# A change to a kernel

A Trainium2 kernel in raw Bass. Each change is traced through the code before it is run; then its result is given, and at the end why.

## The inputs

From the reference program:

~~~python
kernel_name = 'mk_conv_seq_d2_conv_nchw512_r4_6c5825'
~~~

The reference program's inputs, by name, type and shape:

~~~text
x: float32 [32, 128, 32, 32]
L0_conv_gn_w: float32 [128]
L0_conv_gn_b: float32 [128]
L0_conv_qkv_w: float32 [384, 128]
L0_conv_qkv_b: float32 [384]
L0_conv_proj_w: float32 [128, 128]
L0_conv_proj_b: float32 [128]
L1_conv_Wq: float32 [16, 128]
L1_conv_bq: float32 [16]
L1_conv_Wk: float32 [16, 128]
L1_conv_bk: float32 [16]
L1_conv_Wv: float32 [128, 128]
L1_conv_bv: float32 [128]
L1_conv_gamma: float32 [1]
~~~

## The kernel

This version passes the check below.

~~~python
from contextlib import ExitStack
import math
import concourse.bass as bass
from concourse import mybir
F32 = mybir.dt.float32
F16 = mybir.dt.float16
ALU = mybir.AluOpType
ACT = mybir.ActivationFunctionType
AX = mybir.AxisListType
IMAGES = 32
C = 128
N = 1024
HALF = 512
TILES = N // C
PER_HALF = TILES // 2
CQK = C // 8
GROUP = C // 32
EPS = 1e-5
W_UP = 64.0
P_UP = 4096.0
BN = 6
RING = 4
VW = C + 2
GN_STEPS = 7
ROOT_STEPS = 4
K_SIDE, Q_SIDE = 1, 0
PARTS = (K_SIDE, K_SIDE, Q_SIDE, Q_SIDE)
TURNED = (slice(0, C), slice(C, 2 * C))
X_BUFS = 3
PAIRED = 2
SWING, ATTEND, ADD = (1, 0), 3, 4
FIRST_SLOT = -16
SETUP_QK, SETUP_V, SETUP_FOLD, SETUP_QK1, SET_UP = -8, -5, -2, 1, 3
BIASED = -6
def start0(n):
    return n * TILES // 2 if n < PAIRED else (n - PAIRED // 2) * TILES
def start1(n):
    early = start0(PAIRED) + 1 + n * TILES
    return early if n < IMAGES - PAIRED else start1(IMAGES - PAIRED - 1) + TILES + (n - IMAGES + PAIRED) * TILES // 2
LAST_SLOT = start1(IMAGES - 1) + TILES // 2 + ADD
class Tile:
    def __init__(self, layer, n, t, lane, slot):
        self.layer, self.n, self.t, self.lane, self.slot = layer, n, t, lane, slot
        self.p = n % 2
def tiles_of_lane(lane):
    tiles = []
    for layer, start, paired in ((0, start0, range(PAIRED)), (1, start1, range(IMAGES - PAIRED, IMAGES))):
        for n in range(IMAGES):
            for t in range(TILES):
                if n in paired and t % 2 == lane:
                    tiles.append(Tile(layer, n, t, lane, start(n) + t // 2))
                elif n not in paired and layer == lane:
                    tiles.append(Tile(layer, n, t, lane, start(n) + t))
    tiles.sort(key=lambda tile: tile.slot)
    for i, tile in enumerate(tiles):
        tile.i = i
    return tiles
LANES = [tiles_of_lane(lane) for lane in range(2)]
TILE_AT = [{tile.slot: tile for tile in tiles} for tiles in LANES]
class Steps:
    def __init__(self, *parts, first={}):
        steps = [(offset(n) if callable(offset) else start0(n) + offset, n, part)
                 for n in range(IMAGES) for part, offset in enumerate(first.get(n, parts))]
        steps.sort(key=lambda step: step[0])
        self.number = {step[1:]: i + 1 for i, step in enumerate(steps)}
        self.slots = {}
        for slot, n, part in steps:
            self.slots.setdefault(slot, []).append((Image(n), part))
    def at(self, slot):
        return self.slots.get(slot, [])
    def count(self, n, part):
        return self.number[n, part]
class Image:
    def __init__(self, n):
        self.n, self.p = n, n % 2
    def at_least(self, n):
        return self.n >= n
LOADS = Steps(-16)
LOADS_LEFT = -11
STATS = Steps(-12, -11, first={1: (-11, -11), 2: (-9, -8)})
GN = Steps(-10, -9, first={2: (-8, -7)})
ROOT, H_FULL = Steps(-8, first={1: (-9,), 2: (-6,)}), Steps(-7, first={1: (-8,), 2: (-5,)})
H_HEAD, H_TAIL = Steps(-7, first={2: (-5,)}), Steps(-6, first={1: (-7,), 2: (-4,)})
X_BIAS = Steps(-5, first={0: (0,), 1: (1,), 2: (0,), 3: (-4,)})
QK = Steps(-5, -4, -3, 0, first={0: (-5, -4, -3, -2), 1: (-4, -3, -2, -1), 2: (-4, -3, -2, 0)})
QK_SPLIT = Steps(-4, -3, -2, 1, first={0: (-5, -4, -3, -2), 1: (-3, -2, -1, 0), 2: (-3, -2, -1, 1)})
H_TAIL_FIRST = -6
V_SLOTS = {0: (-1, 0), 1: (-1, 0)}
QK1_SLOTS = {0: (6, 7), 1: (8, 11), IMAGES - 1: (10, 11)}
V1_SLOTS = {0: (8, 11), 1: (9, 10), IMAGES - 1: (13, 14)}
V, QK1, V1 = (0, 1), (2, 3), (4, 5)
W = Steps(1, 2, 11, 15, 12, 14,
          first={n: V_SLOTS.get(n, (1, 2)) + QK1_SLOTS.get(n, (11, 15)) + V1_SLOTS.get(n, (12, 14))
                 for n in (0, 1, IMAGES - 1)})
QK1_COPY = Steps(12, 16, first={n: tuple(slot + 1 for slot in QK1_SLOTS[n]) for n in QK1_SLOTS})
X1_BIAS = Steps(15, first={0: (9,), IMAGES - 1: (12,)})
STORE = Steps(lambda n: start1(n) + 9, lambda n: start1(n) + 13,
              first={n: (lambda n: start1(n) + 6, lambda n: start1(n) + 8)
                     for n in range(IMAGES - PAIRED, IMAGES)})
def every_slot(body, first, end=LAST_SLOT + 1):
    for slot in range(first, end):
        body(slot)
def build(nc, x, gn_w, gn_b, qkv_w, qkv_b, proj_w, proj_b, Wq, bq, Wk, bk, Wv, bv, gamma, out):
    ctx = ExitStack()
    with ctx:
        def sb(name, shape, dt=F32):
            return ctx.enter_context(nc.sbuf_tensor(name, shape, dt))
        def ps(name, shape):
            return ctx.enter_context(nc.psum_tensor(name, shape, F32))
        def sem(name):
            return ctx.enter_context(nc.semaphore(name))
        x_img = x.rearrange("b c h w -> b c (h w)")
        out_img = out.rearrange("b c h w -> b c (h w)")
        ident = sb("ident", [C, C])
        group_mean = sb("group_mean", [C, C])
        w_qkv = sb("w_qkv", [C, 3, C])
        w_proj = sb("w_proj", [C, C])
        w_vproj_t = sb("w_proj_t", [C, C])
        w_head = sb("w_head", [C, 3, C], F16)
        w_tail = sb("w_tail", [C, 3, C], F16)
        w1_qk = sb("w1_qk", [2 * CQK, C])
        w1_qk_t = sb("w1_qk_t", [C, 2, C])
        w1_v = sb("w1_v", [C, C])
        w1_v_t = sb("w1_v_t", [C, C])
        gnw = sb("gnw", [C, 1])
        gnb = sb("gnb", [C, 1])
        b_q = sb("b_q", [C, 1])
        b_k = sb("b_k", [C, 1])
        b_v = sb("b_v", [C, 1])
        b_proj = sb("b_proj", [C, 1])
        bias0 = sb("bias0", [C, 1])
        b1_qk = sb("b1_qk", [C, 2])
        b1_masked = sb("b1_masked", [C, 2])
        masks = sb("masks", [C, 2])
        mask_parts = sb("mask_parts", [C, 4])
        b1_v = sb("b1_v", [C, 1])
        gam = sb("gam", [C, 1])
        gam_bv = sb("gam_bv", [C, 1])
        x_raw = sb("x_raw", [C, X_BUFS, N])
        xb = sb("xb", [C, 2, N])
        stats = sb("stats", [C, 2, BN])
        mv = sb("mv", [C, 2])
        minus_half = sb("minus_half", [C, 1])
        warm = sb("warm", [C, 1])
        gs = sb("gs", [C, 8])
        h32 = sb("h32", [C, N])
        h_head = sb("h_head", [C, 2, N], F16)
        h_tail = sb("h_tail", [C, 2, N], F16)
        qk32 = sb("qk32", [C, 2, 2, HALF])
        qk_head = sb("qk_head", [C, 2, 2, N], F16)
        qk_tail = sb("qk_tail", [C, 2, 2, N], F16)
        v_head = sb("v_head", [C, 2, TILES, VW], F16)
        v_tail = sb("v_tail", [C, 2, TILES, C], F16)
        x1 = sb("x1", [C, 2, N])
        x1b = sb("x1b", [C, 2, N])
        qk1 = sb("qk1", [C, 2, 3, HALF], F16)
        qk1_masked = sb("qk1_masked", [C, HALF], F16)
        v1_head = sb("v1_head", [C, 2, TILES, VW], F16)
        v1_tail = sb("v1_tail", [C, 2, TILES, C], F16)
        y = sb("y", [C, 2, HALF])
        prob = sb("prob", [C, 2, N])
        rows = [sb(f"rows{l}", [C, 2, 2, N], F16) for l in range(2)]
        nmax = [sb(f"nmax{l}", [C, TILES]) for l in range(2)]
        ebias = sb("ebias", [C, TILES])
        rinv = [sb(f"rinv{l}", [C, TILES]) for l in range(2)]
        normal = [sb(f"normal{l}", [C, C]) for l in range(2)]
        pt = [sb(f"pt{l}", [C, RING, 2 * TILES, C], F16) for l in range(2)]
        scores = [ps(f"scores{l}", [C, N]) for l in range(2)]
        mixed = [ps(f"mixed{l}", [C, HALF]) for l in range(2)]
        bank_t, bank_w = (ps(f"bank_{b}", [C, HALF]) for b in "tw")
        w_qkv_loaded = sem("w_qkv_loaded")
        w_loaded = sem("w_loaded")
        b_loaded = sem("b_loaded")
        b1_loaded = sem("b1_loaded")
        gn_loaded = sem("gn_loaded")
        waited = sem("waited")
        waited_dve = sem("waited_dve")
        waited_sp = sem("waited_sp")
        consts_made = sem("consts_made")
        setup_pe = sem("setup_pe")
        setup_dve = sem("setup_dve")
        x_loaded = [sem(f"x_loaded{b}") for b in range(X_BUFS)]
        y_stored = [sem(f"y_stored{h}") for h in range(2)]
        gn_dve = sem("gn_dve")
        gn_pe = sem("gn_pe")
        gn_root = sem("gn_root")
        h32_done = sem("h32_done")
        h_head_done = sem("h_head_done")
        h_tail_done = sem("h_tail_done")
        x_biased = sem("x_biased")
        qk_made = sem("qk_made")
        qk_out = sem("qk_out")
        qk_headed = sem("qk_headed")
        qk_tailed = sem("qk_tailed")
        v_headed = sem("v_headed")
        w_made = sem("w_made")
        w_tailed = sem("w_tailed")
        qk1_headed = sem("qk1_headed")
        qk1_copied = sem("qk1_copied")
        v1_headed = sem("v1_headed")
        x1_done = sem("x1_done")
        x1_biased = sem("x1_biased")
        y_done = sem("y_done")
        scored = [sem(f"scored{l}") for l in range(2)]
        maxed = [sem(f"maxed{l}") for l in range(2)]
        ebiased = sem("ebiased")
        exped = [sem(f"exped{l}") for l in range(2)]
        inverted = [sem(f"inverted{l}") for l in range(2)]
        normed = [sem(f"normed{l}") for l in range(2)]
        turned = [sem(f"turned{l}") for l in range(2)]
        row_headed = [sem(f"row_headed{l}") for l in range(2)]
        row_tailed = [sem(f"row_tailed{l}") for l in range(2)]
        swung = [[sem(f"swung{l}_{r}") for r in range(RING)] for l in range(2)]
        attended = [sem(f"attended{l}") for l in range(2)]
        block = ctx.enter_context(nc.Block())
        B_LOADS, B1_LOADS, W_LOADS = 6, 16, 4
        DVE_QK, DVE_B_Q, DVE_V, DVE_FOLD, DVE_BIAS, DVE_QK1, DVE_ALL = 4, 5, 7, 9, 10, 12, 20
        def swings(tile):
            return 16 * (tile.i // RING + 1)
        def qk_bank(im, j):
            if im.n == 0 and j in (1, 2):
                return scores[1][:, (j - 1) * HALF:j * HALF]
            return bank_t[:, :] if im.n else bank_w[:, :]
        def two_before(tile):
            return LANES[tile.lane][tile.i - 2] if tile.i >= 2 else None
        @block.sync
        def _(sp):
            col = lambda v: v.rearrange("(p a) -> p a", a=1)
            def load_x(im):
                if im.at_least(X_BUFS):
                    sp.wait_ge(x_biased, im.n - X_BUFS + 1)
                    sp.wait_ge(h32_done, im.n - X_BUFS + 1)
                    sp.wait_ge(h_head_done, im.n - X_BUFS + 1)
                sp.dma_start(x_raw[:, im.n % X_BUFS, :], x_img[im.n]).then_inc(x_loaded[im.n % X_BUFS], 16)
            def store_y(im, h):
                sp.wait_ge(y_done, im.n * TILES + PER_HALF * (h + 1))
                sp.dma_start(out_img[im.n, :, h * HALF:(h + 1) * HALF], y[:, h, :]).then_inc(y_stored[h], 16)
            def swing(tile):
                l, i = tile.lane, tile.i
                sp.wait_ge(row_tailed[l], i + 1)
                sp.sem_inc(waited_sp, 1)
                if i >= RING:
                    sp.wait_ge(attended[l], i - RING + 1)
                    sp.sem_inc(waited_sp, 1)
                sp.dma_start_transpose(pt[l][:, i % RING, :, :],
                                       rows[l][:, i % 2, :, :].rearrange("p s n -> p (s n)")
                                       ).then_inc(swung[l][i % RING], 16)
            def body(slot):
                for im, _ in LOADS.at(slot):
                    load_x(im)
                if tile := TILE_AT[0].get(slot - SWING[0]):
                    swing(tile)
                for im, h in STORE.at(slot):
                    store_y(im, h)
                if tile := TILE_AT[1].get(slot - SWING[1]):
                    swing(tile)
            load_x(Image(0))
            for j in range(3):
                sp.dma_start(w_qkv[:, j, :], qkv_w[j * C:(j + 1) * C, :]).then_inc(w_qkv_loaded, 16)
            load_x(Image(1))
            for dst, src in ((w_proj[:, :], proj_w), (w1_v[:, :], Wv), (w1_qk[0:CQK, :], Wq),
                             (w1_qk[CQK:2 * CQK, :], Wk)):
                sp.dma_start(dst, src).then_inc(w_loaded, 16)
            for h in range(2):
                for r in range(8):
                    src = bk if (r < 4) == (h == 0) else bq
                    sp.dma_start(b1_qk[r * CQK:(r + 1) * CQK, h:h + 1], col(src)).then_inc(b1_loaded, 16)
            every_slot(body, LOADS_LEFT)
            for h in range(2):
                sp.wait_ge(y_stored[h], 16 * IMAGES)
        @block.gpsimd
        def _(pool):
            nc.gpsimd.memset(ident[:, :], 0.0).then_inc(consts_made, 1)
            nc.gpsimd.memset(group_mean[:, :], 1.0 / GROUP).then_inc(consts_made, 1)
            pool.wait_ge(consts_made, 2)
            nc.gpsimd.affine_select(out=ident[:, :], in_=ident[:, :], compare_op=ALU.not_equal, fill=1.0,
                                    base=0, pattern=[[-1, C]], channel_multiplier=1).then_inc(consts_made, 1)
            gm = group_mean[:, :].rearrange("p (g e) -> p g e", e=GROUP)
            nc.gpsimd.affine_select(out=gm, in_=gm, compare_op=ALU.is_ge, fill=0.0, base=0,
                                    pattern=[[-GROUP, C // GROUP], [0, GROUP]],
                                    channel_multiplier=1).then_inc(consts_made, 1)
            nc.gpsimd.memset(minus_half[:, :], -0.5).then_inc(consts_made, 1)
            pool.wait_ge(consts_made, 5)
            nc.gpsimd.affine_select(out=gm, in_=gm, compare_op=ALU.is_ge, fill=0.0, base=GROUP - 1,
                                    pattern=[[GROUP, C // GROUP], [0, GROUP]],
                                    channel_multiplier=-1).then_inc(consts_made, 1)
            nc.gpsimd.memset(v_head[:, :, :, C:VW], 1.0).then_inc(consts_made, 1)
            nc.gpsimd.memset(v1_head[:, :, :, C:VW], 1.0).then_inc(consts_made, 1)
            def stand_apart():
                pool.sem_inc(waited, 1)
            def head_row0(tile):
                pool.wait_ge(exped[0], tile.i + 1)
                stand_apart()
                if early := two_before(tile):
                    pool.wait_ge(swung[0][early.i % RING], swings(early))
                    stand_apart()
                nc.gpsimd.tensor_scalar(rows[0][:, tile.i % 2, 0, :], prob[:, tile.i % 2, :], 1.0, 1.0, ALU.mult,
                                        ALU.mult).then_inc(row_headed[0], 1)
            def tail_row0(tile):
                pool.wait_ge(row_headed[0], tile.i + 1)
                nc.gpsimd.tensor_tensor(rows[0][:, tile.i % 2, 1, :], prob[:, tile.i % 2, :],
                                        rows[0][:, tile.i % 2, 0, :], ALU.subtract).then_inc(row_tailed[0], 1)
            def gn_root_out(im):
                s = im.n * ROOT_STEPS
                if im.n == 0:
                    pool.wait_ge(gn_loaded, 32)
                    stand_apart()
                if im.at_least(1):
                    pool.wait_ge(h_head_done, im.n)
                    stand_apart()
                pool.wait_ge(gn_dve, im.n * GN_STEPS + GN_STEPS)
                nc.gpsimd.tensor_tensor(gs[:, 3:4], gs[:, 6:7], minus_half[:, :],
                                        ALU.pow).then_inc(gn_root, 1)
                pool.wait_ge(gn_root, s + 1)
                nc.gpsimd.tensor_tensor(gs[:, 4:5], gs[:, 3:4], gnw[:, :], ALU.mult).then_inc(gn_root, 1)
                pool.wait_ge(gn_root, s + 2)
                nc.gpsimd.tensor_tensor(gs[:, 7:8], gs[:, 0:1], gs[:, 4:5], ALU.mult).then_inc(gn_root, 1)
                pool.wait_ge(gn_root, s + 3)
                nc.gpsimd.tensor_tensor(gs[:, 5:6], gnb[:, 0:1], gs[:, 7:8], ALU.subtract).then_inc(gn_root, 1)
            def h_full(im):
                pool.wait_ge(gn_root, im.n * ROOT_STEPS + ROOT_STEPS)
                stand_apart()
                nc.gpsimd.tensor_scalar(h32[:, :], x_raw[:, im.n % X_BUFS, :], gs[:, 4:5], gs[:, 5:6], ALU.mult,
                                        ALU.add).then_inc(h32_done, 1)
            def h_tail_out(im):
                pool.wait_ge(h_head_done, im.n + 1)
                pool.wait_ge(h32_done, im.n + 1)
                nc.gpsimd.tensor_tensor(h_tail[:, im.p, :], h32[:, :], h_head[:, im.p, :],
                                        ALU.subtract).then_inc(h_tail_done, 1)
            def x_bias(im):
                if im.n == 0:
                    pool.wait_ge(setup_dve, DVE_BIAS)
                if im.at_least(2):
                    pool.wait_ge(x1_done, im.n * TILES - TILES)
                    stand_apart()
                nc.gpsimd.tensor_scalar(xb[:, im.p, :], x_raw[:, im.n % X_BUFS, :], bias0[:, 0:1], 1.0, ALU.add,
                                        ALU.mult).then_inc(x_biased, 1)
            def x1_bias(im):
                pool.wait_ge(x1_done, im.n * TILES + TILES)
                stand_apart()
                if im.at_least(2):
                    pool.wait_ge(y_done, im.n * TILES - TILES)
                    stand_apart()
                nc.gpsimd.tensor_scalar(x1b[:, im.p, :], x1[:, im.p, :], gam_bv[:, 0:1], 1.0,
                                        ALU.add, ALU.mult).then_inc(x1_biased, 1)
            def qk_split(im, j):
                s, h = PARTS[j], j % 2
                part = (slice(None), im.p, s, slice(h * HALF, (h + 1) * HALF))
                pool.wait_ge(qk_out, QK.count(im.n, j))
                stand_apart()
                if im.n == 1 and j == 0:
                    pool.wait_ge(qk_tailed, 4)
                    stand_apart()
                nc.gpsimd.tensor_scalar(qk_head[part], qk32[:, s, h, :], 1.0, 1.0, ALU.mult,
                                        ALU.mult).then_inc(qk_headed, 1)
                pool.wait_ge(qk_headed, QK_SPLIT.count(im.n, j))
                nc.gpsimd.tensor_tensor(qk_tail[part], qk32[:, s, h, :], qk_head[part],
                                        ALU.subtract).then_inc(qk_tailed, 1)
            def body(slot):
                for im, _ in ROOT.at(slot):
                    gn_root_out(im)
                for im, _ in H_FULL.at(slot):
                    h_full(im)
                for im, _ in H_TAIL.at(slot):
                    if im.n:
                        h_tail_out(im)
                for im, _ in X1_BIAS.at(slot):
                    x1_bias(im)
                for im, _ in X_BIAS.at(slot):
                    x_bias(im)
                for im, j in QK_SPLIT.at(slot):
                    if im.n:
                        qk_split(im, j)
                if tile := TILE_AT[0].get(slot):
                    head_row0(tile)
                    tail_row0(tile)
            every_slot(body, FIRST_SLOT)
        @block.scalar
        def _(act):
            col = lambda v: v.rearrange("(p a) -> p a", a=1)
            def exponent0(tile):
                act.wait_ge(ebiased, tile.i + 1)
                if tile.i >= 2:
                    act.wait_ge(row_tailed[0], tile.i - 1)
                nc.scalar.activation(prob[:, tile.i % 2, :], scores[0][:, :], ACT.Exp,
                                     bias=ebias[:, tile.i % TILES:tile.i % TILES + 1], scale=1.0).then_inc(exped[0], 1)
            def exponent1(tile):
                act.wait_ge(maxed[1], tile.i + 1)
                nc.scalar.activation(scores[1][:, :], scores[1][:, :], ACT.Exp,
                                     bias=nmax[1][:, tile.i % TILES:tile.i % TILES + 1],
                                     scale=1.0).then_inc(exped[1], 1)
            def head_row1(tile):
                if early := two_before(tile):
                    act.wait_ge(swung[1][early.i % RING], swings(early))
                act.wait_ge(exped[1], tile.i + 1)
                nc.scalar.activation(rows[1][:, tile.i % 2, 0, :], scores[1][:, :], ACT.Copy,
                                     scale=P_UP).then_inc(row_headed[1], 1)
            def norm(tile):
                l = tile.lane
                act.wait_ge(inverted[l], tile.i + 1)
                nc.scalar.activation(normal[l][:, :], mixed[l][:, 0:C], ACT.Copy,
                                     scale=rinv[l][:, tile.i % TILES:tile.i % TILES + 1]).then_inc(normed[l], 1)
            def qk_copy_out(im, j):
                s, h = PARTS[j], j % 2
                act.wait_ge(qk_made, QK.count(im.n, j))
                if im.at_least(1):
                    act.wait_ge(qk_tailed, QK_SPLIT.count(im.n - 1, j))
                bias, scale = (b_q, C ** -0.5 / W_UP) if s == Q_SIDE else (b_k, 1.0 / W_UP)
                nc.scalar.activation(qk32[:, s, h, :], qk_bank(im, j), ACT.Identity, bias=bias[:, 0:1],
                                     scale=scale).then_inc(qk_out, 1)
            def qk1_mask_out(im, h):
                act.wait_ge(w_made, W.count(im.n, QK1[h]))
                nc.scalar.activation(qk1_masked[:, :], bank_w[:, :], ACT.Identity, bias=b1_masked[:, h:h + 1],
                                     scale=masks[:, h:h + 1]).then_inc(qk1_headed, 1)
            def qk1_copy(im, h):
                act.wait_ge(w_tailed, W.count(im.n, QK1[h]))
                queries, copy = ((slice(64, 128), slice(0, 64)), (slice(0, 64), slice(64, 128)))[h]
                nc.scalar.activation(qk1[copy, im.p, 2, :], qk1[queries, im.p, h, :],
                                     ACT.Copy).then_inc(qk1_copied, 1)
            def h_head_out(im):
                act.wait_ge(gn_root, im.n * ROOT_STEPS + ROOT_STEPS)
                if im.at_least(2):
                    act.wait_ge(w_made, W.count(im.n - 2, V[1]))
                nc.scalar.activation(h_head[:, im.p, :], x_raw[:, im.n % X_BUFS, :], ACT.Identity, bias=gs[:, 5:6],
                                     scale=gs[:, 4:5]).then_inc(h_head_done, 1)
            def v_head_out(im, h):
                act.wait_ge(w_made, W.count(im.n, V[h]))
                nc.scalar.activation(v_head[:, im.p, PER_HALF * h:PER_HALF * (h + 1), 0:C],
                                     bank_w[:, :].rearrange("p (t c) -> p t c", c=C), ACT.Copy,
                                     scale=1.0 / W_UP).then_inc(v_headed, 1)
            def v1_head_out(im, h):
                act.wait_ge(w_made, W.count(im.n, V1[h]))
                nc.scalar.activation(v1_head[:, im.p, PER_HALF * h:PER_HALF * (h + 1), 0:C],
                                     bank_w[:, :].rearrange("p (t c) -> p t c", c=C),
                                     ACT.Copy).then_inc(v1_headed, 1)
            def body(slot):
                for im, h in QK1_COPY.at(slot):
                    qk1_copy(im, h)
                if tile := TILE_AT[1].get(slot):
                    exponent1(tile)
                    head_row1(tile)
                if tile := TILE_AT[0].get(slot):
                    exponent0(tile)
                for im, part in W.at(slot):
                    if part in V:
                        v_head_out(im, part - V[0])
                    elif part in QK1:
                        qk1_mask_out(im, part - QK1[0])
                    else:
                        v1_head_out(im, part - V1[0])
                for im, j in QK.at(slot):
                    qk_copy_out(im, j)
                for im, _ in H_HEAD.at(slot):
                    h_head_out(im)
                for lane in range(2):
                    if tile := TILE_AT[lane].get(slot - ATTEND):
                        norm(tile)
            act.dma_start(gnw[:, :], col(gn_w)).then_inc(gn_loaded, 16)
            act.dma_start(gnb[:, :], col(gn_b)).then_inc(gn_loaded, 16)
            for dst, src in ((b_q, col(qkv_b[0:C])), (b_k, col(qkv_b[C:2 * C])),
                             (b_v, col(qkv_b[2 * C:3 * C])), (b_proj, col(proj_b)), (b1_v, col(bv)),
                             (gam, col(gamma).partition_broadcast(C))):
                act.dma_start(dst[:, :], src).then_inc(b_loaded, 16)
            act.wait_ge(consts_made, 8)
            nc.scalar.activation(warm[:, :], minus_half[:, :], ACT.Exp)
            every_slot(body, FIRST_SLOT, BIASED)
            act.wait_ge(b_loaded, 16 * B_LOADS)
            act.wait_ge(setup_dve, DVE_B_Q)
            every_slot(body, BIASED, SET_UP)
            act.wait_ge(b1_loaded, 16 * B1_LOADS)
            act.wait_ge(setup_dve, DVE_ALL)
            every_slot(body, SET_UP)
        @block.vector
        def _(dve):
            def row_max(tile):
                l = tile.lane
                dve.wait_ge(scored[l], tile.i + 1)
                nc.vector.reduce_max(nmax[l][:, tile.i % TILES:tile.i % TILES + 1], scores[l][:, :], AX.X,
                                     negate=True).then_inc(maxed[l], 1)
            def exp_bias(tile):
                at = slice(tile.i % TILES, tile.i % TILES + 1)
                dve.wait_ge(maxed[0], tile.i + 1)
                nc.vector.tensor_scalar(ebias[:, at], nmax[0][:, at], math.log(P_UP), 1.0,
                                        ALU.add, ALU.mult).then_inc(ebiased, 1)
            def invert(tile):
                l = tile.lane
                dve.wait_ge(attended[l], tile.i + 1)
                nc.vector.reciprocal(rinv[l][:, tile.i % TILES:tile.i % TILES + 1],
                                     mixed[l][:, C:C + 1]).then_inc(inverted[l], 1)
            def tail_row1(tile):
                dve.wait_ge(row_headed[1], tile.i + 1)
                nc.vector.scalar_tensor_tensor(out=rows[1][:, tile.i % 2, 1, :], in0=scores[1][:, :], scalar=P_UP,
                                               in1=rows[1][:, tile.i % 2, 0, :], op0=ALU.mult,
                                               op1=ALU.subtract).then_inc(row_tailed[1], 1)
            def x1_out(tile):
                n, t, cols = tile.n, tile.t, slice(tile.t * C, (tile.t + 1) * C)
                if t == 0:
                    dve.wait_ge(x_biased, n + 1)
                    if n >= 2:
                        dve.wait_ge(x1_biased, n - 1)
                nc.vector.tensor_tensor(x1[:, tile.p, cols], bank_t[:, TURNED[tile.lane]], xb[:, tile.p, cols],
                                        ALU.add).then_inc(x1_done, 1)
            def y_out(tile):
                n, t, cols = tile.n, tile.t, slice(tile.t * C, (tile.t + 1) * C)
                h = t // PER_HALF
                if t == 0:
                    dve.wait_ge(x1_biased, n + 1)
                if t % PER_HALF == 0 and n >= 1:
                    dve.wait_ge(y_stored[h], n * 16)
                nc.vector.tensor_tensor(y[:, h, (t % PER_HALF) * C:(t % PER_HALF + 1) * C],
                                        bank_t[:, TURNED[tile.lane]], x1b[:, tile.p, cols],
                                        ALU.add).then_inc(y_done, 1)
            def gn_first(im, h):
                if h == 0:
                    dve.wait_ge(x_loaded[im.n % X_BUFS], 16 * (im.n // X_BUFS) + 16)
                nc.vector.bn_stats(stats[:, h, :], x_raw[:, im.n % X_BUFS, h * HALF:(h + 1) * HALF]).then_inc(gn_dve, 1)
                if h == 1:
                    dve.wait_ge(gn_dve, im.n * GN_STEPS + 2)
                    dve.sem_inc(waited_dve, 1)
                    nc.vector.bn_aggr(mv[:, :], stats[:, :, :]).then_inc(gn_dve, 1)
            def gn_second(im):
                s = im.n * GN_STEPS
                dve.wait_ge(gn_dve, s + 3)
                if im.at_least(1):
                    dve.wait_ge(gn_root, im.n * ROOT_STEPS)
                dve.wait_ge(gn_pe, im.n * 2 + 1)
                mean = bank_t[:, 0:1]
                nc.vector.tensor_copy(gs[:, 0:1], mean).then_inc(gn_dve, 1)
                nc.vector.tensor_tensor(gs[:, 1:2], mv[:, 0:1], mean, ALU.subtract).then_inc(gn_dve, 1)
                dve.wait_ge(gn_dve, s + 5)
                nc.vector.tensor_scalar(gs[:, 2:3], gs[:, 1:2], gs[:, 1:2], mv[:, 1:2],
                                        ALU.mult, ALU.add).then_inc(gn_dve, 1)
            def gn_third(im):
                dve.wait_ge(gn_pe, im.n * 2 + 2)
                nc.vector.tensor_scalar(gs[:, 6:7], bank_t[:, 1:2], EPS, 1.0, ALU.add,
                                        ALU.mult).then_inc(gn_dve, 1)
            def qk1_tail_out(im, h):
                dve.wait_ge(qk1_headed, im.n * 2 + h + 1)
                nc.vector.scalar_tensor_tensor(out=qk1[:, im.p, h, :], in0=bank_w[:, :], scalar=b1_qk[:, h:h + 1],
                                               in1=qk1_masked[:, :], op0=ALU.add,
                                               op1=ALU.subtract).then_inc(w_tailed, 1)
            def v_tail_out(im, h):
                dve.wait_ge(v_headed, im.n * 2 + h + 1)
                ts = slice(PER_HALF * h, PER_HALF * (h + 1))
                nc.vector.scalar_tensor_tensor(out=v_tail[:, im.p, ts, :],
                                               in0=bank_w[:, :].rearrange("p (t c) -> p t c", c=C),
                                               scalar=1.0 / W_UP, in1=v_head[:, im.p, ts, 0:C], op0=ALU.mult,
                                               op1=ALU.subtract).then_inc(w_tailed, 1)
            def v1_tail_out(im, h):
                dve.wait_ge(v1_headed, im.n * 2 + h + 1)
                ts = slice(PER_HALF * h, PER_HALF * (h + 1))
                nc.vector.tensor_tensor(v1_tail[:, im.p, ts, :], bank_w[:, :].rearrange("p (t c) -> p t c", c=C),
                                        v1_head[:, im.p, ts, 0:C], ALU.subtract).then_inc(w_tailed, 1)
            def h_tail_first():
                dve.wait_ge(h_head_done, 1)
                dve.wait_ge(h32_done, 1)
                nc.vector.tensor_tensor(h_tail[:, 0, :], h32[:, :], h_head[:, 0, :],
                                        ALU.subtract).then_inc(h_tail_done, 1)
            def qk_split_first(j):
                s, h = PARTS[j], j % 2
                part = (slice(None), 0, s, slice(h * HALF, (h + 1) * HALF))
                dve.wait_ge(qk_out, j + 1)
                nc.vector.tensor_copy(qk_head[part], qk32[:, s, h, :]).then_inc(qk_headed, 1)
                dve.wait_ge(qk_headed, j + 1)
                nc.vector.tensor_tensor(qk_tail[part], qk32[:, s, h, :], qk_head[part],
                                        ALU.subtract).then_inc(qk_tailed, 1)
            def setup_qk():
                dve.wait_ge(setup_pe, 2)
                for i, j in enumerate((K_SIDE, Q_SIDE)):
                    turned_w = mixed[0][:, j * C:(j + 1) * C]
                    nc.vector.tensor_scalar(w_head[:, j, :], turned_w, W_UP, 1.0,
                                            ALU.mult, ALU.mult).then_inc(setup_dve, 1)
                    dve.wait_ge(setup_dve, 2 * i + 1)
                    nc.vector.scalar_tensor_tensor(out=w_tail[:, j, :], in0=turned_w, scalar=W_UP,
                                                   in1=w_head[:, j, :], op0=ALU.mult,
                                                   op1=ALU.subtract).then_inc(setup_dve, 1)
                dve.wait_ge(b_loaded, 16 * B_LOADS)
                nc.vector.tensor_scalar(b_q[:, :], b_q[:, :], C ** -0.5, 1.0, ALU.mult,
                                        ALU.mult).then_inc(setup_dve, 1)
            def setup_v():
                dve.wait_ge(setup_pe, 4)
                nc.vector.tensor_copy(w_vproj_t[:, :], mixed[1][:, 0:C]).then_inc(setup_dve, 1)
                nc.vector.tensor_scalar(w1_v_t[:, :], mixed[1][:, C:2 * C], gam[:, 0:1], 1.0, ALU.mult,
                                        ALU.mult).then_inc(setup_dve, 1)
            def setup_fold():
                dve.wait_ge(setup_pe, 7)
                nc.vector.tensor_scalar(w_head[:, 2, :], mixed[1][:, 2 * C:3 * C], W_UP, 1.0,
                                        ALU.mult, ALU.mult).then_inc(setup_dve, 1)
                dve.wait_ge(setup_dve, DVE_FOLD - 1)
                nc.vector.scalar_tensor_tensor(out=w_tail[:, 2, :], in0=mixed[1][:, 2 * C:3 * C],
                                               scalar=W_UP, in1=w_head[:, 2, :], op0=ALU.mult,
                                               op1=ALU.subtract).then_inc(setup_dve, 1)
                nc.vector.tensor_tensor(bias0[:, :], mixed[0][:, 3 * C:3 * C + 1], b_proj[:, :],
                                        ALU.add).then_inc(setup_dve, 1)
                nc.vector.tensor_tensor(gam_bv[:, :], gam[:, :], b1_v[:, :], ALU.mult).then_inc(setup_dve, 1)
            def setup_qk1():
                for h in range(2):
                    for r in range(8):
                        src = 2 * C + (CQK if (r < 4) == (h == 0) else 0)
                        done = nc.vector.tensor_copy(w1_qk_t[:, h, r * CQK:(r + 1) * CQK],
                                                     mixed[0][:, src:src + CQK])
                done.then_inc(setup_dve, 1)
                dve.wait_ge(consts_made, 8)
                low, high = ident[:, 0:64], ident[:, 64:128]
                odd = lambda v: v.rearrange("p (g e) -> p g e", e=32)[:, :, CQK:2 * CQK]
                for j, cells in enumerate((odd(low), high[:, 32:64], low[:, 32:64], odd(high))):
                    axes = AX.XY if j in (0, 3) else AX.X
                    nc.vector.tensor_reduce(mask_parts[:, j:j + 1], cells, axes, ALU.add).then_inc(setup_dve, 1)
                dve.wait_ge(setup_dve, DVE_QK1 + 4)
                for h in range(2):
                    nc.vector.tensor_tensor(masks[:, h:h + 1], mask_parts[:, 2 * h:2 * h + 1],
                                            mask_parts[:, 2 * h + 1:2 * h + 2], ALU.add).then_inc(setup_dve, 1)
                dve.wait_ge(setup_dve, DVE_QK1 + 6)
                dve.wait_ge(b1_loaded, 16 * B1_LOADS)
                for h in range(2):
                    nc.vector.tensor_tensor(b1_masked[:, h:h + 1], masks[:, h:h + 1], b1_qk[:, h:h + 1],
                                            ALU.mult).then_inc(setup_dve, 1)
            def body(slot):
                if tile := TILE_AT[1].get(slot):
                    row_max(tile)
                if tile := TILE_AT[0].get(slot):
                    row_max(tile)
                    exp_bias(tile)
                added = [lane[slot - ADD] for lane in TILE_AT if slot - ADD in lane]
                for tile in added:
                    dve.wait_ge(turned[tile.lane], tile.i + 1)
                for tile in added:
                    (x1_out, y_out)[tile.layer](tile)
                if tile := TILE_AT[1].get(slot):
                    tail_row1(tile)
                for lane in TILE_AT:
                    if tile := lane.get(slot - ATTEND):
                        invert(tile)
                for im, part in W.at(slot):
                    if part in V:
                        v_tail_out(im, part - V[0])
                    elif part in QK1:
                        qk1_tail_out(im, part - QK1[0])
                    else:
                        v1_tail_out(im, part - V1[0])
                for im, h in STATS.at(slot):
                    gn_first(im, h)
                if slot == H_TAIL_FIRST:
                    h_tail_first()
                for im, step in GN.at(slot):
                    (gn_second, gn_third)[step](im)
                for im, j in QK_SPLIT.at(slot):
                    if im.n == 0:
                        qk_split_first(j)
            every_slot(body, FIRST_SLOT, SETUP_QK)
            setup_qk()
            every_slot(body, SETUP_QK, SETUP_V)
            setup_v()
            every_slot(body, SETUP_V, SETUP_FOLD)
            setup_fold()
            every_slot(body, SETUP_FOLD, SETUP_QK1)
            setup_qk1()
            every_slot(body, SETUP_QK1)
        @block.tensor
        def _(pe):
            mm = nc.tensor.matmul
            def split_product(dst, a_head, a_tail, b_head, b_tail, start=True, stop=True):
                mm(dst, a_head, b_head, start=start, stop=False)
                mm(dst, a_head, b_tail, start=False, stop=False)
                return mm(dst, a_tail, b_head, start=False, stop=stop)
            def scores_free(tile):
                if tile.i:
                    pe.wait_ge((exped[0], row_tailed[1])[tile.lane], tile.i)
            def score0(tile, h):
                p, t, into = tile.p, tile.t, scores[tile.lane]
                if h == 0:
                    scores_free(tile)
                    if t % PER_HALF < 2:
                        pe.wait_ge(qk_tailed, max(QK_SPLIT.count(tile.n, j) for j in range(3 if t < PER_HALF else 4)))
                ns, cols = slice(t * C, (t + 1) * C), slice(h * HALF, (h + 1) * HALF)
                done = split_product(into[:, cols],
                                     qk_head[:, p, Q_SIDE, ns], qk_tail[:, p, Q_SIDE, ns],
                                     qk_head[:, p, K_SIDE, cols], qk_tail[:, p, K_SIDE, cols])
                if h == 1:
                    done.then_inc(scored[tile.lane], 1)
            def score1(tile):
                n, p, t, into = tile.n, tile.p, tile.t, scores[tile.lane]
                scores_free(tile)
                if t < 2:
                    pe.wait_ge(qk1_copied, n * 2 + 2)
                half, ns = t // PER_HALF, slice((t % PER_HALF) * C, (t % PER_HALF + 1) * C)
                for h, low in enumerate((slice(0, 64), slice(64, 128))):
                    queries = half if h != half else 2
                    done = mm(into[:, h * HALF:(h + 1) * HALF], qk1[low, p, queries, ns],
                              qk1[low, p, h, :], start=True, stop=True)
                done.then_inc(scored[tile.lane], 1)
            def attend(tile):
                l, i, p = tile.lane, tile.i, tile.p
                r = i % RING
                vh, vt = ((v_head, v_tail), (v1_head, v1_tail))[tile.layer]
                pe.wait_ge(swung[l][r], swings(tile))
                if tile.t < 2:
                    pe.wait_ge(w_tailed, W.count(tile.n, (V, V1)[tile.layer][1]))
                if i:
                    pe.wait_ge(normed[l], i)
                for m in range(TILES):
                    head, tail = pt[l][:, r, m, :], pt[l][:, r, TILES + m, :]
                    mm(mixed[l][:, 0:C + 1], head, vh[:, p, m, 0:C + 1], start=(m == 0), stop=False)
                    mm(mixed[l][:, 0:C], head, vt[:, p, m, :], start=False, stop=False)
                    done = mm(mixed[l][:, 0:C + 1], tail, vh[:, p, m, 0:C + 1], start=False,
                              stop=(m == TILES - 1))
                done.then_inc(attended[l], 1)
            def adds_done(slot):
                for lane in TILE_AT:
                    if tile := lane.get(slot - ADD):
                        pe.wait_ge((x1_done, y_done)[tile.layer], tile.n * TILES + tile.t + 1)
            def evicted_here(slot):
                for im, j in QK.at(slot):
                    pe.wait_ge(qk_out, QK.count(im.n, j))
                for im, step in GN.at(slot):
                    pe.wait_ge(gn_dve, im.n * GN_STEPS + 6 + step)
            def back(tile):
                l = tile.lane
                pe.wait_ge(normed[l], tile.i + 1)
                nc.tensor.transpose(bank_t[:, TURNED[l]], normal[l][:, :], ident[:, :]).then_inc(turned[l], 1)
            def bank_t_read():
                if made["qk"]:
                    pe.wait_ge(qk_out, made["qk"])
                if made["gn"]:
                    pe.wait_ge(gn_dve, made["gn"])
            made = {"qk": 0, "gn": 0, "w": 0}
            def bank_w_read():
                if made["w"]:
                    pe.wait_ge(w_tailed, made["w"])
                made["w"] += 1
            def qk_project(im, j):
                s, h = PARTS[j], j % 2
                if j == 0:
                    pe.wait_ge(h_tail_done, im.n + 1)
                    pe.wait_ge(h_head_done, im.n + 1)
                if im.n:
                    bank_t_read()
                elif j == 3:
                    pe.wait_ge(qk_out, 1)
                made["qk"] += 1
                cols = slice(h * HALF, (h + 1) * HALF)
                split_product(qk_bank(im, j), w_head[:, s, :], w_tail[:, s, :],
                              h_head[:, im.p, cols], h_tail[:, im.p, cols]).then_inc(qk_made, 1)
            def v_project(im, h):
                pe.wait_ge(h_tail_done, im.n + 1)
                pe.wait_ge(h_head_done, im.n + 1)
                if im.n == 0:
                    pe.wait_ge(qk_out, 4)
                    pe.wait_ge(setup_dve, DVE_FOLD)
                bank_w_read()
                for j in range(PER_HALF):
                    ns = slice((PER_HALF * h + j) * C, (PER_HALF * h + j + 1) * C)
                    done = split_product(bank_w[:, j * C:(j + 1) * C], h_head[:, im.p, ns],
                                         h_tail[:, im.p, ns], w_head[:, 2, :], w_tail[:, 2, :])
                done.then_inc(w_made, 1)
            def qk1_project(im, h):
                pe.wait_ge(x1_done, im.n * TILES + PER_HALF * (h + 1))
                bank_w_read()
                mm(bank_w[:, :], w1_qk_t[:, h, :], x1[:, im.p, h * HALF:(h + 1) * HALF],
                   start=True, stop=True).then_inc(w_made, 1)
            def v1_project(im, h):
                pe.wait_ge(x1_done, im.n * TILES + PER_HALF * (h + 1))
                bank_w_read()
                for j in range(PER_HALF):
                    ns = slice((PER_HALF * h + j) * C, (PER_HALF * h + j + 1) * C)
                    done = mm(bank_w[:, j * C:(j + 1) * C], x1[:, im.p, ns], w1_v_t[:, :],
                              start=True, stop=True)
                done.then_inc(w_made, 1)
            def gn_product(im, step):
                bank_t_read()
                if step == 0:
                    if im.n == 0:
                        pe.wait_ge(consts_made, 6)
                    pe.wait_ge(gn_dve, im.n * GN_STEPS + 3)
                    src = mv[:, 0:1]
                else:
                    pe.wait_ge(gn_dve, im.n * GN_STEPS + 6)
                    src = gs[:, 2:3]
                made["gn"] = im.n * GN_STEPS + 6 + step
                mm(bank_t[:, step:step + 1], group_mean[:, :], src, start=True,
                   stop=True).then_inc(gn_pe, 1)
            def setup_turns():
                pe.wait_ge(w_qkv_loaded, 16 * 3)
                pe.wait_ge(consts_made, 8)
                for j in range(2):
                    nc.tensor.transpose(mixed[0][:, j * C:(j + 1) * C], w_qkv[:, j, :],
                                        ident[:, :]).then_inc(setup_pe, 1)
                pe.wait_ge(w_loaded, 16 * W_LOADS)
                nc.tensor.transpose(mixed[1][:, 0:C], w_proj[:, :], ident[:, :]).then_inc(setup_pe, 1)
                nc.tensor.transpose(mixed[1][:, C:2 * C], w1_v[:, :], ident[:, :]).then_inc(setup_pe, 1)
                pe.wait_ge(setup_dve, DVE_QK)
                nc.tensor.transpose(mixed[0][:, 2 * C:2 * C + 2 * CQK], w1_qk[:, :],
                                    ident[0:2 * CQK, 0:2 * CQK]).then_inc(setup_pe, 1)
            def setup_fold():
                pe.wait_ge(setup_dve, DVE_V)
                pe.wait_ge(b_loaded, 16 * B_LOADS)
                mm(mixed[1][:, 2 * C:3 * C], w_qkv[:, 2, :], w_vproj_t[:, :], start=True,
                   stop=True).then_inc(setup_pe, 1)
                mm(mixed[0][:, 3 * C:3 * C + 1], w_vproj_t[:, :], b_v[:, :], start=True,
                   stop=True).then_inc(setup_pe, 1)
            def body(slot):
                here = [lane.get(slot - ATTEND) for lane in TILE_AT]
                for tile in here:
                    if tile:
                        attend(tile)
                for im, part in W.at(slot):
                    if part in V:
                        v_project(im, part - V[0])
                    elif part in QK1:
                        qk1_project(im, part - QK1[0])
                    else:
                        v1_project(im, part - V1[0])
                adds_done(slot)
                for im, j in QK.at(slot):
                    qk_project(im, j)
                for im, step in GN.at(slot):
                    gn_product(im, step)
                first, second = (lane.get(slot + 1) for lane in TILE_AT)
                if first and first.layer == 0:
                    score0(first, 0)
                elif first:
                    score1(first)
                if second and second.layer == 1:
                    score1(second)
                elif second:
                    score0(second, 0)
                    score0(second, 1)
                if first and first.layer == 0:
                    score0(first, 1)
                evicted_here(slot)
                for tile in here:
                    if tile:
                        back(tile)
            every_slot(body, FIRST_SLOT, SETUP_QK)
            setup_turns()
            every_slot(body, SETUP_QK, SETUP_FOLD)
            setup_fold()
            every_slot(body, SETUP_FOLD, SET_UP)
            pe.wait_ge(setup_dve, DVE_ALL)
            every_slot(body, SET_UP)
_INS = ['x', 'L0_conv_gn_w', 'L0_conv_gn_b', 'L0_conv_qkv_w', 'L0_conv_qkv_b', 'L0_conv_proj_w',
        'L0_conv_proj_b', 'L1_conv_Wq', 'L1_conv_bq', 'L1_conv_Wk', 'L1_conv_bk', 'L1_conv_Wv',
        'L1_conv_bv', 'L1_conv_gamma']
def kernel(**inputs):
    import numpy as _np
    import concourse.bacc as _bacc
    from concourse import mybir as _mybir
    from concourse.bass_utils import run_bass_kernel_spmd as _run
    nc = _bacc.Bacc("TRN2", target_bir_lowering=False, num_devices=1)
    arrays, args = {}, []
    for name in _INS:
        a = _np.ascontiguousarray(inputs[name])
        arrays[f"in_{name}_dram"] = a
        args.append(nc.dram_tensor(f"in_{name}_dram", a.shape, _mybir.dt.from_np(a.dtype), kind="ExternalInput").ap())
    out = nc.dram_tensor("out_dram", inputs['x'].shape, _mybir.dt.float32, kind="ExternalOutput").ap()
    build(nc, *args, out)
    r = _run(nc, [arrays], core_ids=[0])
    return r.results[0]["out_dram"]
~~~

## The check

Each version is built for the chip and then run in the instruction-level simulator with its race detector on. The run must end, and the outputs must be finite and agree with the reference within bounds. A version can fail by a data race, a semaphore race, a deadlock, NaN or inf, wrong values, a read of memory that it has not written, or a refusal by the build. The simulator fills memory that was never written with NaN and refuses most reads of bytes that still belong to an earlier tile. The race detector takes semaphore waits and drains, with what follows from them, as order. Queue order serves between TensorE's matmuls and transposes, except in the row-tile case below; on another engine it does not order a compute instruction's write after an earlier compute instruction's read, whatever the distance. It also counts as data races, when nothing orders them, two engines on one PSUM bank and 32-partition quadrant, reads included; two matmuls from different row tiles of one tiling mode into one bank and quadrant; and two Pool instructions in which different Q7 cores both read or both write the same 16 partitions, the cores being counted from each operand's start partition. A wait on an engine's compute instruction covers its earlier compute instructions. Most reads of SBUF or PSUM bytes last written under another tensor's name are refused, padding included.

## Change 1, to the kernel above

~~~diff
--- before.py
+++ after.py
@@ -27,6 +27,7 @@
 PARTS = (K_SIDE, K_SIDE, Q_SIDE, Q_SIDE)
 TURNED = (slice(0, C), slice(C, 2 * C))
 X_BUFS = 3
+V1_BUFS = 3
 PAIRED = 2
 SWING, ATTEND, ADD = (1, 0), 3, 4
 FIRST_SLOT = -16
@@ -75,24 +76,26 @@
         self.n, self.p = n, n % 2
     def at_least(self, n):
         return self.n >= n
-LOADS = Steps(-16)
+LOADS = Steps(-21, first={n: (-16,) for n in range(4)})
 LOADS_LEFT = -11
-STATS = Steps(-12, -11, first={1: (-11, -11), 2: (-9, -8)})
-GN = Steps(-10, -9, first={2: (-8, -7)})
-ROOT, H_FULL = Steps(-8, first={1: (-9,), 2: (-6,)}), Steps(-7, first={1: (-8,), 2: (-5,)})
-H_HEAD, H_TAIL = Steps(-7, first={2: (-5,)}), Steps(-6, first={1: (-7,), 2: (-4,)})
+STATS = Steps(-19, -16, first={0: (-12, -11), 1: (-11, -11), 2: (-9, -8), 3: (-12, -11), 4: (-16, -16)})
+GN = Steps(-15, -14, first={0: (-10, -9), 1: (-10, -9), 2: (-8, -7), 3: (-10, -9)})
+ROOT = Steps(-13, first={0: (-8,), 1: (-9,), 2: (-6,), 3: (-8,)})
+H_FULL = Steps(-9, first={0: (-7,), 1: (-8,), 2: (-5,), 3: (-7,)})
+H_HEAD = Steps(-11, first={0: (-7,), 1: (-7,), 2: (-5,), 3: (-7,)})
+H_TAIL = Steps(-6, first={1: (-7,), 2: (-4,)})
 X_BIAS = Steps(-5, first={0: (0,), 1: (1,), 2: (0,), 3: (-4,)})
 QK = Steps(-5, -4, -3, 0, first={0: (-5, -4, -3, -2), 1: (-4, -3, -2, -1), 2: (-4, -3, -2, 0)})
 QK_SPLIT = Steps(-4, -3, -2, 1, first={0: (-5, -4, -3, -2), 1: (-3, -2, -1, 0), 2: (-3, -2, -1, 1)})
 H_TAIL_FIRST = -6
-V_SLOTS = {0: (-1, 0), 1: (-1, 0)}
+V_SLOTS = {0: (-1, 0), 1: (-1, 0), 2: (1, 2)}
 QK1_SLOTS = {0: (6, 7), 1: (8, 11), IMAGES - 1: (10, 11)}
 V1_SLOTS = {0: (8, 11), 1: (9, 10), IMAGES - 1: (13, 14)}
 V, QK1, V1 = (0, 1), (2, 3), (4, 5)
-W = Steps(1, 2, 11, 15, 12, 14,
-          first={n: V_SLOTS.get(n, (1, 2)) + QK1_SLOTS.get(n, (11, 15)) + V1_SLOTS.get(n, (12, 14))
-                 for n in (0, 1, IMAGES - 1)})
-QK1_COPY = Steps(12, 16, first={n: tuple(slot + 1 for slot in QK1_SLOTS[n]) for n in QK1_SLOTS})
+W = Steps(-4, 0, 9, 14, 10, 15,
+          first={n: V_SLOTS.get(n, (-4, 0)) + QK1_SLOTS.get(n, (9, 14)) + V1_SLOTS.get(n, (10, 15))
+                 for n in (0, 1, 2, IMAGES - 1)})
+QK1_COPY = Steps(10, 15, first={n: tuple(slot + 1 for slot in QK1_SLOTS[n]) for n in QK1_SLOTS})
 X1_BIAS = Steps(15, first={0: (9,), IMAGES - 1: (12,)})
 STORE = Steps(lambda n: start1(n) + 9, lambda n: start1(n) + 13,
               first={n: (lambda n: start1(n) + 6, lambda n: start1(n) + 8)
@@ -155,8 +158,8 @@
         x1b = sb("x1b", [C, 2, N])
         qk1 = sb("qk1", [C, 2, 3, HALF], F16)
         qk1_masked = sb("qk1_masked", [C, HALF], F16)
-        v1_head = sb("v1_head", [C, 2, TILES, VW], F16)
-        v1_tail = sb("v1_tail", [C, 2, TILES, C], F16)
+        v1_head = sb("v1_head", [C, V1_BUFS, TILES, VW], F16)
+        v1_tail = sb("v1_tail", [C, V1_BUFS, TILES, C], F16)
         y = sb("y", [C, 2, HALF])
         prob = sb("prob", [C, 2, N])
         rows = [sb(f"rows{l}", [C, 2, 2, N], F16) for l in range(2)]
@@ -430,7 +433,7 @@
                                      scale=1.0 / W_UP).then_inc(v_headed, 1)
             def v1_head_out(im, h):
                 act.wait_ge(w_made, W.count(im.n, V1[h]))
-                nc.scalar.activation(v1_head[:, im.p, PER_HALF * h:PER_HALF * (h + 1), 0:C],
+                nc.scalar.activation(v1_head[:, im.n % V1_BUFS, PER_HALF * h:PER_HALF * (h + 1), 0:C],
                                      bank_w[:, :].rearrange("p (t c) -> p t c", c=C),
                                      ACT.Copy).then_inc(v1_headed, 1)
             def body(slot):
@@ -549,8 +552,8 @@
             def v1_tail_out(im, h):
                 dve.wait_ge(v1_headed, im.n * 2 + h + 1)
                 ts = slice(PER_HALF * h, PER_HALF * (h + 1))
-                nc.vector.tensor_tensor(v1_tail[:, im.p, ts, :], bank_w[:, :].rearrange("p (t c) -> p t c", c=C),
-                                        v1_head[:, im.p, ts, 0:C], ALU.subtract).then_inc(w_tailed, 1)
+                nc.vector.tensor_tensor(v1_tail[:, im.n % V1_BUFS, ts, :], bank_w[:, :].rearrange("p (t c) -> p t c", c=C),
+                                        v1_head[:, im.n % V1_BUFS, ts, 0:C], ALU.subtract).then_inc(w_tailed, 1)
             def h_tail_first():
                 dve.wait_ge(h_head_done, 1)
                 dve.wait_ge(h32_done, 1)
@@ -693,6 +696,7 @@
                 l, i, p = tile.lane, tile.i, tile.p
                 r = i % RING
                 vh, vt = ((v_head, v_tail), (v1_head, v1_tail))[tile.layer]
+                b = (p, tile.n % V1_BUFS)[tile.layer]
                 pe.wait_ge(swung[l][r], swings(tile))
                 if tile.t < 2:
                     pe.wait_ge(w_tailed, W.count(tile.n, (V, V1)[tile.layer][1]))
@@ -700,9 +704,9 @@
                     pe.wait_ge(normed[l], i)
                 for m in range(TILES):
                     head, tail = pt[l][:, r, m, :], pt[l][:, r, TILES + m, :]
-                    mm(mixed[l][:, 0:C + 1], head, vh[:, p, m, 0:C + 1], start=(m == 0), stop=False)
-                    mm(mixed[l][:, 0:C], head, vt[:, p, m, :], start=False, stop=False)
-                    done = mm(mixed[l][:, 0:C + 1], tail, vh[:, p, m, 0:C + 1], start=False,
+                    mm(mixed[l][:, 0:C + 1], head, vh[:, b, m, 0:C + 1], start=(m == 0), stop=False)
+                    mm(mixed[l][:, 0:C], head, vt[:, b, m, :], start=False, stop=False)
+                    done = mm(mixed[l][:, 0:C + 1], tail, vh[:, b, m, 0:C + 1], start=False,
                               stop=(m == TILES - 1))
                 done.then_inc(attended[l], 1)
             def adds_done(slot):
~~~

### Trace

1. The diff, in order.
- `V1_BUFS = 3`: a constant.
- `LOADS`: images 4 and later move from offset -16 to -21. This touches `x_raw` and `x_loaded`, and moves the SP waits on `x_biased`, `h32_done`, `h_head_done`.
- `STATS`, `GN`, `ROOT`, `H_FULL`, `H_HEAD`: later images move earlier; images 0 to 3 have explicit entries. They touch `stats`, `mv`, `gs`, `h32`, `h_head`, bank_t. `H_TAIL` keeps its values.
- `V_SLOTS`, `W`, `QK1_COPY`: bank_w work moves, with counts on `w_made` and `w_tailed`.
- `v1_head`, `v1_tail`: three buffers, indexed by `n % V1_BUFS` in the ACT write, the DVE write and the PE reads in `attend`.

2. Start slots. `start0(0)=0`, `start0(1)=4`, and from n=2 on `(n-1)*8`: 8, 16, 24, 32, up to 240 for n=31. Loads: image 0 at -16 and image 1 at -12, both issued before the SP loop at -11; image 2 at -8; image 3 at 0; image 4 at 24-21=3; image 5 at 11; image 31 at 219. The order stays ascending.

3. New buffers. The growth is 2080 B for `v1_head` and 2048 B for `v1_tail` per partition. Large tensors: x_raw 12288, xb 8192, h32/h_head/h_tail 12288, qk32/qk_head/qk_tail 24576, v pair 8256, x1/x1b 16384, qk1 pair 4096, v1 pair 12384, y 4096, prob 8192, rows 16384, normals 1024, pt 32768, weights and constants 7680. These make 168608 B plus under 1 KiB of small vectors. The Trainium skill's SBUF page gives about 208 KiB usable, so there is room.

4. Is column 128 of the third v1 buffer written? `nc.gpsimd.memset(v1_head[:, :, :, C:VW], 1.0)` covers the whole second axis, so it includes buffer 2, under the same name. PE waits `consts_made` 8 in `setup_turns`. Writer and reader both use `n % 3` for layer 1, and `b` falls back to `p` for layer 0. This closes.

5. Statistics order. Image 3 has stats at 16-12=4 and 5, GN at 6 and 7. Image 4 has stats at 24-16=8 and 8, GN at 9 and 10, root at 11. Image 2 has stats at -1 and 0, GN at 0 and 1. Image 5 has stats at 13 and 16, GN at 17 and 18. The running counts `im.n * GN_STEPS` match this order: all seven steps of image 3 end at slot 7, before image 4's first at 8. This closes.

6. W order at the start. Image 0: -1, 0, 6, 7, 8, 11. Image 1: 3, 4, 12, 15, 13, 14. Image 2: 9, 10, 17, 22, 18, 23. Image 3's V falls at 12 and 16. `W.count` numbers come from the sorted list that every engine shares. Nothing here differs from before in slots up to 4.

7. The moved load waits. `load_x(im)` for n=4 runs `sp.wait_ge(x_biased, im.n - X_BUFS + 1)`, which is 2. `X_BIAS` order: image 0 at slot 0, image 1 at 4+1=5, image 2 at 8, image 3 at 12, image 4 at 19. The second increment of `x_biased` is therefore Pool's instruction in slot 5. SP meets the wait in slot 3. Before the change the same load stood at 24-16=8, after that producer. The other two waits, `h32_done` 2 and `h_head_done` 2, come from image 1 at slots -4 and -3, and are met.

8. Question: can Pool reach slot 5 while SP stands in slot 3? In SP's body the loads come first, then `swing(TILE_AT[0].get(slot - SWING[0]))`, then stores, then the lane 1 swing. With SWING[0]=1, slot 3 swings the lane 0 tile of slot 2. Lane 0 holds image 0's even tiles at slots 0..3 and image 1's at 4..7, so index i equals the slot here. While the load waits, the swing of i=2 has not been issued; those of i=0 and i=1 were issued in SP slots 1 and 2.

9. Pool in slot 3: `head_row0` of i=3 has `two_before` i=1 and waits `swung[0][1]` for 16, which SP slot 2 supplies. That passes, given its `exped` count. Pool in slot 4: `head_row0` of i=4 has `two_before` i=2 and waits `swung[0][2]` for `swings(early)` = 16*(2//4+1) = 16. The only DMA on that semaphore up to then is the swing of i=2, which stands behind the load in SP's stream.

10. Could x_bias of image 1 come before that wait? In Pool's body `X_BIAS.at(slot)` does precede `head_row0`, but only within one slot: image 1 is in slot 5, and slot 4 holds the i=4 wait. Pool's stream is in order, so slot 5 is not reached. `x_biased` has no other incrementer: it stays at 1, from slot 0.

11. The cycle: SP slot 3 waits for `x_biased` 2; that needs Pool slot 5; Pool slot 4 waits for `swung[0][2]` 16; that needs SP's swing of i=2 after the load. No timing can avoid it, since each engine's waits run in program order and both producers lie behind the waits. Whether ACT or PE run ahead makes no difference.

12. Does a slack of this kind recur? Image 5's load at slot 11 waits `x_biased` 3, from Pool slot 8, so it would pass. Image 6 at 19 waits for 4, from slot 12. Only image 4 lies ahead of its producer.

13. Could some other fault be met first? Up to slot 3 no read, write or wait count differs from the earlier schedule, apart from the larger v1 tensors and image 4's early load, which blocks before its DMA. The reuse of `h_head` and the v1 buffers by later images lies beyond the stop. The forecast is a deadlock between SP and Pool near slots 3 and 4, certain on every schedule.

Verdict before the run: it deadlocks (chance of passing: 2 in 100).

### Result

The version deadlocked.

~~~text
DeadlockException: Deadlock detected!
simulate(): machine quiescent with 9 timeline(s) still parked — deadlock:
  Core 0: SP waits for PL, PL waits for SP.
  Core 0: SP is stuck at I-99 (EventSemaphore, just before kernel.py:237): x_biased (Sem122) is 1 and must be >= 2. PL I-2982 (TensorScalarPtr, kernel.py:339) would add 1, but comes 3 instructions after I-2978, where PL is stuck; 30 more instructions would add to it.
  Core 0: PL is stuck at I-2978 (EventSemaphore, just before kernel.py:300): swung0_2 (Sem155) is 0 and must be >= 16. SP I-103 (DmaTransposeAnt, kernel.py:248) would add 16, but comes 3 instructions after I-99, where SP is stuck; 63 more instructions would add to it.
  Core 0: PE is stuck at I-15664 (EventSemaphore, just before kernel.py:707): swung0_2 (Sem155) is 0 and must be >= 16. SP I-103 (DmaTransposeAnt, kernel.py:248) would add 16, but comes 3 instructions after I-99, where SP is stuck; 63 more instructions would add to it.
  Core 0: ACT is stuck at I-6151 (EventSemaphore, just before kernel.py:399): swung1_3 (Sem160) is 0 and must be >= 16. SP I-106 (DmaTransposeAnt, kernel.py:248) would add 16, but comes 5 instructions after I-99, where SP is stuck; 63 more instructions would add to it.
  Core 0: DVE is stuck at I-10305 (TensorScalarPtr, kernel.py:495): row_headed1 (Sem150) is 5 and must be >= 6. ACT I-6152 (Acti
~~~

## Trying a fix

Steps 7 to 11 found this: SP at I-99 needs `x_biased` 2 from PL I-2982, while PL at I-2978 needs `swung0_2` 16 from SP I-103. Image 4's load must follow Pool's slot 5 yet precede its slot 8 statistics; slot 6 gives both.

~~~diff
--- before.py
+++ after.py
@@ -77,5 +77,5 @@
     def at_least(self, n):
         return self.n >= n
-LOADS = Steps(-21, first={n: (-16,) for n in range(4)})
+LOADS = Steps(-21, first={**{n: (-16,) for n in range(4)}, 4: (-18,)})
 LOADS_LEFT = -11
 STATS = Steps(-19, -16, first={0: (-12, -11), 1: (-11, -11), 2: (-9, -8), 3: (-12, -11), 4: (-16, -16)})
~~~

The load now stands at 24-18=6. Pool reaches `x_bias` of image 1 in slot 5 with swings SP has already issued, so the cycle opens; DVE's `x_loaded` wait in slot 8 follows the load. Image 5's load stays at 11, later ones keep -21. The risk is a fault in the moved `W`, `H_HEAD` or `GN` steps that the stop hid; recounted, their reuse of `h_head`, `h32`, `gs`, `v_head` and `qk1` is ordered. Chance of passing: 90 in 100.

The patched version passed the check.

The run confirms that moving image 4's load to slot 6 cures the fault; it was not run on a chip. No wait changed, and three of the five slots of advance are given up for image 4 alone. The cause's "must follow Pool's slot 5" holds for the transfer, not its place in SP's stream: by the code, slot 4 already puts the swing of i=2 ahead of it. Nor is the run a proof of each moved `W` or `H_HEAD` hunk.

## Why change 1 failed

The rule comes from the code and the message: each engine meets its waits in program order, so a cycle forms when both producers lie behind the waits. Before the change, image 4's load stood in slot 8, after the swings that Pool needed to reach image 1's `x_bias`. The waits and the order are in the program itself, so a chip would hang too (not run); the Trainium skill's page on hangs lists an unsatisfiable set of semaphore waits as a cause.

The trace in hindsight. The forecast of a deadlock was right, and for the reported cause; steps 7 to 11 decided it. Step 3 has a false figure: "qk1 pair 4096". `qk1` is 2 x 3 x 512 x 2 = 6144 B and `qk1_masked` is 1024 B, 7168 B together, so "These make 168608 B" should be 171680 B. There is still room. The later reuse of `h_head` and the v1 buffers was left open in step 13; the pass of the patched version settles it for the checker, since that version keeps those lines.

To carry over. When a load is moved earlier on a queue that also issues other transfers, find the slot in which each semaphore it waits for is raised, and check that reaching that slot does not need a transfer queued behind the load.
